# A change to a kernel

A Trainium2 kernel in raw Bass. Each change is traced through the code before it is run; then its result is given, and at the end why.

## The inputs

From the reference program:

~~~python
kernel_name = 'mk_dlrm_tower_d1_rec_r8_78af04'
~~~

The reference program's inputs, by name, type and shape:

~~~text
dense_ctx: float32 [2048, 16]
ids: int32 [2048, 32]
tbl_0: float32 [1000, 64]
tbl_1: float32 [1000, 64]
tbl_2: float32 [12500, 64]
tbl_3: float32 [125000, 64]
tbl_4: float32 [1250, 64]
tbl_5: float32 [125000, 64]
tbl_6: float32 [125000, 64]
tbl_7: float32 [12500, 64]
tbl_8: float32 [1000, 64]
tbl_9: float32 [1250, 64]
tbl_10: float32 [12500, 64]
tbl_11: float32 [12500, 64]
tbl_12: float32 [1250, 64]
tbl_13: float32 [12500, 64]
tbl_14: float32 [1000, 64]
tbl_15: float32 [12500, 64]
tbl_16: float32 [1250, 64]
tbl_17: float32 [1250, 64]
tbl_18: float32 [1000, 64]
tbl_19: float32 [1000, 64]
tbl_20: float32 [1250, 64]
tbl_21: float32 [12500, 64]
tbl_22: float32 [1000, 64]
tbl_23: float32 [1000, 64]
tbl_24: float32 [1250, 64]
tbl_25: float32 [1250, 64]
tbl_26: float32 [12500, 64]
tbl_27: float32 [1000, 64]
tbl_28: float32 [1000, 64]
tbl_29: float32 [1250, 64]
tbl_30: float32 [1000, 64]
tbl_31: float32 [1000, 64]
W_top1: float32 [512, 512]
b_top1: float32 [512]
W_top2: float32 [512, 256]
b_top2: float32 [256]
W_top3: float32 [256, 1]
L0_rec_kernel: float32 [64, 496, 64]
~~~

## The kernel

This version passes the check below.

~~~python
import numpy as np
import concourse.bass as bass
from concourse import mybir
from contextlib import ExitStack
F32 = mybir.dt.float32
F32R = mybir.dt.float32r
U32 = mybir.dt.uint32
ALU = mybir.AluOpType
ACT = mybir.ActivationFunctionType
B = 2048
F = 32
D = 64
H = D // 2
N1, N2 = 512, 256
CTX = 16
NB = 256
NCH = B // NB
BT = NB // 128
GF = 4
NG = F // GF
NP = F // 2
KCOLS = F * (F - 1) // 2 * D
KPIECE = 1024
NPIECE = KCOLS // KPIECE
NZ = 4
XR, PR, UR, ER, SR, WR = 3, 6, 4, 4, 2, 2
LAG = 5
FOLD_EVERY = 2
SELW = 64
LEAVES = (4, 3, 2, 1)
FC = 512
def owner_columns():
    at, col = {}, 0
    for i in range(F):
        for g in [i // GF] + list(range(i // GF)):
            n = min(GF, i - GF * g)
            at[i, g] = (col, n)
            col += 2 * n * H
    return at
class Event:
    def __init__(self, kind, pair, leaf):
        self.kind, self.pair, self.leaf = kind, pair, leaf
        self.owners = {"cross": [(0, 0, 4), (1, 1, 4)], "inner": [(0, 0, 2), (1, 1, 3)],
                       "single": [(0, 1, 1)]}[kind]
def event_plan():
    events = []
    for g in range(NG):
        a, b = 2 * g, 2 * g + 1
        cross = [[Event("cross", m, leaf) for leaf in range(g)] for m in (a, b)]
        inner, single = Event("inner", b, g), Event("single", a, g)
        if g == NG - 1:
            events += cross[0] + [single] + cross[1] + [inner]
        elif g == 5:
            events += cross[0] + [inner, single] + cross[1]
        else:
            events += cross[0] + cross[1] + [inner, single]
    d, inner_slot = 0, {}
    for ev in events:
        if ev.kind != "single":
            ev.slot = d
            d += 1
            if ev.kind == "inner":
                inner_slot[ev.leaf] = ev.slot
    for ev in events:
        if ev.kind == "single":
            ev.slot = inner_slot[ev.leaf]
    assert d == NZ * 16
    return events, inner_slot
EVENTS, INNER_SLOT = event_plan()
NE = len(EVENTS)
NBATCH = NE // 2
SLOTS = NZ * 16
def z_place(slot, owner, k):
    return slot // 16, 32 * (2 * (slot % 2) + owner) + 4 * (slot // 2 % 8) + k
Z_LAST = [max(n // 2 for n, ev in enumerate(EVENTS) if ev.slot // 16 == z) for z in range(NZ)]
assert all(EVENTS[2 * b + 2].slot // 16 == z + 1 for z, b in enumerate(Z_LAST[:-1]))
PREFETCH = [("U", 0, 58), ("U", 1, 60), ("U", 2, 65), ("Q", 0, 66), ("Q", 1, 68)]
PREPS = [("U", 3, 0), ("U", 4, 2), ("U", 5, 3), ("Q", 2, 4)]
for _g in range(3, NG):
    PREPS += [("U", 2 * _g, _g * (_g - 1)), ("U", 2 * _g + 1, _g * (_g - 1) + 2), ("Q", _g, _g * (_g - 1) + 4)]
NPREP = len(PREFETCH) + len(PREPS)
ORDER = {(k, n): i for i, (k, n, _) in enumerate(PREFETCH + PREPS)}
SPLITS = {m: e - 2 for k, m, e in PREPS if k == "U" and m > 3}
SPLITS_NEXT = {0: 56, 1: 58, 2: 63, 3: 70}
MLP_AT = [7, 9, 11, 13, 15, 17, 19]
WEIGHTS_AT = [1, 3, 8, 10, 12, 14]
M1, M2 = N1 // 128, N2 // 128
NMLP = M1 + M2 + 1
FOLDED = [b for b in range(NBATCH) if b % FOLD_EVERY == FOLD_EVERY - 1
          and all(ev.kind == "cross" for ev in EVENTS[2 * b:2 * b + 2])]
NFOLD = len(FOLDED)
LAST_EVENT = {m: max(n for n, ev in enumerate(EVENTS) if ev.pair == m) for m in range(NP)}
LAST_LEAF = {g: max(n for n, ev in enumerate(EVENTS) if ev.leaf == g) for g in range(NG)}
FIRST_EVENT = {m: min(n for n, ev in enumerate(EVENTS) if ev.pair == m) for m in range(NP)}
FIRST_LEAF = {g: min(n for n, ev in enumerate(EVENTS) if ev.leaf == g) for g in range(NG)}
KAT = owner_columns()
def pieces_needed(e):
    end = max(KAT[2 * ev.pair + f, ev.leaf][0] + KAT[2 * ev.pair + f, ev.leaf][1] * H + 128
              for ev in EVENTS[:e + 1] for _, f, _ in ev.owners)
    return min(NPIECE, -(-end // KPIECE))
def pieces_at(e):
    before = 0 if e < 0 else pieces_needed(min(e + 3, NE - 1))
    upto = pieces_needed(min(e + 4, NE - 1)) if e < NE - 1 else NPIECE
    return range(before, upto)
def count(chunk, per_chunk, k):
    return chunk * per_chunk + k
def positive(chunk, per_chunk, k):
    return not isinstance(chunk, int) or count(chunk, per_chunk, k) > 0
def dlrm_tower(nc, dense_t, ids, tables, w1, b1, w2, b2, w3, kmat, ident_in, sel_in, out):
    ids_v = ids.rearrange("(c t p) f -> c p t f", t=BT, p=128)
    dense_v = dense_t.rearrange("f (c b) -> c f b", b=NB)
    out_v = out.rearrange("(c b) o -> c o b", b=NB)
    ctx = ExitStack()
    with ctx:
        def sb(name, shape, dt=F32):
            return ctx.enter_context(nc.sbuf_tensor(name, shape, dt))
        def sem(name):
            return ctx.enter_context(nc.semaphore(name))
        split_k = sb("split_k", [128, KCOLS], F32R)
        leaf_q = sb("leaf_q", [128, NG, 2 * NB])
        emb_hl = sb("emb_hl", [128, UR, 2, NB], F32R)
        emb_lh = sb("emb_lh", [128, UR, 2, NB], F32R)
        rows_hl = sb("rows_hl", [128, 2, BT, 2, 2 * D])
        rows = sb("rows", [128, ER, BT, GF, D])
        prod = sb("prod", [128, PR, 2, 2, NB])
        zs = sb("zs", [128, NZ, NB])
        spare = sb("spare", [128, SR * KPIECE])
        weights = spare[:, 0:WR * NZ * 128].rearrange("p (r k n) -> p r k n", r=WR, k=NZ)
        h1 = spare[:, WR * NZ * 128:].rearrange("p (m b) -> p m b", m=M1)
        sel = sb("sel", [128, len(LEAVES), SELW])
        ident = sb("ident", [128, 128])
        ids_sb = sb("ids_sb", [128, BT, F], U32)
        b1_sb = sb("b1_sb", [128, M1])
        b2_sb = sb("b2_sb", [128, M2])
        w3_sb = sb("w3_sb", [128, M2])
        h2 = zs[:, 0:M2, :]
        y_row = h1[0:1, 0, :]
        tiles = [ctx.enter_context(nc.psum_tensor(f"tile{i}", [128, 2 * FC], F32)) for i in range(XR)]
        zacc = ctx.enter_context(nc.psum_tensor("zacc", [128, FC], F32))
        misc = ctx.enter_context(nc.psum_tensor("misc", [128, FC], F32))
        consts_in = sem("consts_in")
        weights_in = [sem(f"weights_in{i}") for i in range(WR)]
        ids_in = sem("ids_in")
        slot_free = sem("slot_free")
        block_free = sem("block_free")
        row_ready = sem("row_ready")
        gathered = [sem(f"gathered{i}") for i in range(ER)]
        staged = [sem(f"staged{i}") for i in range(SR)]
        k_high = sem("k_high")
        k_low = sem("k_low")
        high_made = sem("high_made")
        low_made = sem("low_made")
        prep_filled = sem("prep_filled")
        prep_kept = sem("prep_kept")
        swapped = [sem(f"swapped{i}") for i in range(UR)]
        tile_done = sem("tile_done")
        mult_done = sem("mult_done")
        folded = sem("folded")
        selected = sem("selected")
        z_kept = sem("z_kept")
        dense_in = sem("dense_in")
        mlp_filled = sem("mlp_filled")
        mlp_kept = sem("mlp_kept")
        out_stored = sem("out_stored")
        block = ctx.enter_context(nc.Block())
        def staging(p):
            return spare[:, (p % SR) * KPIECE:(p % SR + 1) * KPIECE]
        @block.gpsimd
        def _(pool):
            def load_ids(c):
                pool.dma_start(ids_sb[:], ids_v[c]).then_inc(ids_in, 16)
                pool.wait_ge(ids_in, count(c, 16, 16))
            def gather(c, g):
                prev, pg = (c, g - ER) if g >= ER else (c - 1, g - ER + NG)
                if positive(prev, NP, 2 * pg + 2):
                    pool.wait_ge(low_made, count(prev, NP, 2 * pg + 2))
                if positive(prev, NPREP, ORDER["Q", pg] + 1):
                    pool.wait_ge(prep_filled, count(prev, NPREP, ORDER["Q", pg] + 1))
                pool.sem_inc(slot_free, 1)
                for f in range(GF):
                    for t in range(BT):
                        field = GF * g + f
                        pool.indirect_dma_start(
                            rows[:, g % ER, t, f, :], None, tables[field],
                            bass.IndirectOffsetOnAxis(ap=ids_sb[:, t, field:field + 1], axis=0),
                        ).then_inc(gathered[g % ER], 16)
            def chunk(c, last):
                for g in range(2, NG):
                    gather(c, g)
                if not last:
                    for g in range(NG - ER, NG):
                        pool.wait_ge(gathered[g % ER], count(c, 2 * GF * BT * 16, 2 * GF * BT * 16))
                    load_ids(c + 1)
                    gather(c + 1, 0)
                    gather(c + 1, 1)
            load_ids(0)
            gather(0, 0)
            gather(0, 1)
            chunk(0, False)
            with pool.Fori(1, NCH - 1) as c:
                chunk(c, False)
            chunk(NCH - 1, True)
        @block.sync
        def _(sp):
            def stage(p):
                if positive(0, 0, p - SR + 1):
                    sp.wait_ge(k_low, count(0, 0, p - SR + 1))
                src = kmat[:, p * KPIECE:(p + 1) * KPIECE]
                sp.dma_start(staging(p)[0:D], src).then_inc(staged[p % SR], 16)
                sp.dma_start(staging(p)[D:2 * D], src).then_inc(staged[p % SR], 16)
            def swap(c, m):
                sp.wait_ge(prep_kept, count(c, NPREP, ORDER["U", m] + 1))
                s = m % UR
                sp.dma_start(emb_lh[0:D, s].bitcast(F32), emb_hl[D:2 * D, s].bitcast(F32)).then_inc(swapped[s], 16)
                sp.dma_start(emb_lh[D:2 * D, s].bitcast(F32), emb_hl[0:D, s].bitcast(F32)).then_inc(swapped[s], 16)
            def load_dense(c, z):
                sp.wait_ge(z_kept, count(c, NZ, z + 1))
                sp.sem_inc(block_free, 1)
                for g, slot in INNER_SLOT.items():
                    if slot // 16 == z:
                        row = z_place(slot, 0, 3)[1]
                        sp.dma_start(zs[row:row + 33:32, z, :], dense_v[c, 2 * g:2 * g + 2, :]).then_inc(dense_in, 16)
            def load_weights(c, step):
                if step >= WR:
                    sp.wait_ge(mlp_filled, count(c, NMLP, step - WR + 1))
                src = w1[step] if step < M1 else w2[step - M1]
                sp.dma_start(weights[:, step % WR], src).then_inc(weights_in[step % WR], 16)
            def store(c):
                sp.wait_ge(mlp_kept, count(c, NMLP, NMLP))
                sp.sem_inc(row_ready, 1)
                sp.dma_start(out_v[c], y_row).then_inc(out_stored, 16)
            def chunk(c, first, last):
                for e in range(NE):
                    if first:
                        for p in pieces_at(e):
                            if p + SR < NPIECE:
                                stage(p + SR)
                    for kind, m, at in PREPS:
                        if kind == "U" and at == e:
                            swap(c, m)
                    for kind, m, at in PREFETCH:
                        if kind == "U" and at == e and not last:
                            swap(c + 1, m)
                    for z in range(NZ):
                        if e == 2 * Z_LAST[z] + LAG:
                            load_dense(c, z)
                        if e == 2 * Z_LAST[z] + LAG - NE and not first:
                            load_dense(c - 1, z)
                    if e in WEIGHTS_AT and not first:
                        load_weights(c - 1, WEIGHTS_AT.index(e))
                    if e == MLP_AT[-1] and not first:
                        store(c - 1)
            for p in range(SR):
                stage(p)
            sp.dma_start(ident[:], ident_in).then_inc(consts_in, 16)
            sp.dma_start(sel[:], sel_in).then_inc(consts_in, 16)
            sp.dma_start(b1_sb[:], b1).then_inc(consts_in, 16)
            sp.dma_start(b2_sb[:], b2).then_inc(consts_in, 16)
            sp.dma_start(w3_sb[:], w3).then_inc(consts_in, 16)
            for p in pieces_at(-1):
                if p + SR < NPIECE:
                    stage(p + SR)
            for m in range(3):
                swap(0, m)
            chunk(0, True, False)
            sp.wait_ge(k_low, NPIECE)
            with sp.Fori(1, NCH - 1) as c:
                chunk(c, False, False)
            chunk(NCH - 1, False, True)
            load_dense(NCH - 1, NZ - 1)
            for step in range(M1 + M2):
                load_weights(NCH - 1, step)
            store(NCH - 1)
            sp.wait_ge(out_stored, 16 * NCH)
        @block.scalar
        def _(act):
            def k_high_part(p):
                act.wait_ge(staged[p % SR], 32 * (p // SR + 1))
                nc.scalar.copy(split_k[:, p * KPIECE:(p + 1) * KPIECE], staging(p)).then_inc(k_high, 1)
            def high_part(c, m):
                g = m // 2
                act.wait_ge(gathered[g % ER], count(c, 2 * GF * BT * 16, (g // ER + 1) * GF * BT * 16))
                prev, pm = (c, m - 2) if m >= 2 else (c - 1, m - 2 + NP)
                if positive(prev, NPREP, ORDER["U", pm] + 1):
                    act.wait_ge(prep_filled, count(prev, NPREP, ORDER["U", pm] + 1))
                f = GF // 2 * (m % 2)
                nc.scalar.copy(rows_hl[:, m % 2, :, :, 0:D].bitcast(F32R),
                               rows[:, g % ER, :, f:f + 2, :]).then_inc(high_made, 1)
            def keep_prep(c, kind, n):
                act.wait_ge(prep_filled, count(c, NPREP, ORDER[kind, n] + 1))
                if kind == "U":
                    prev, pm = (c, n - UR) if n >= UR else (c - 1, n - UR + NP)
                    if positive(prev, NE, LAST_EVENT[pm] + 1):
                        act.wait_ge(tile_done, count(prev, NE, LAST_EVENT[pm] + 1))
                    nc.scalar.copy(emb_hl[:, n % UR].rearrange("p f b -> p (f b)"), misc[:, :]).then_inc(prep_kept, 1)
                else:
                    if positive(c - 1, NE, LAST_LEAF[n] + 1):
                        act.wait_ge(mult_done, count(c - 1, NE, LAST_LEAF[n] + 1))
                    nc.scalar.copy(leaf_q[:, n], misc[:, :]).then_inc(prep_kept, 1)
            def keep_z(c, z):
                act.wait_ge(selected, count(c, NBATCH, Z_LAST[z] + 1))
                if positive(c, NMLP, 0):
                    act.wait_ge(mlp_filled, count(c, NMLP, 0))
                nc.scalar.copy(zs[:, z, :], zacc[:, 0:NB]).then_inc(z_kept, 1)
            def keep_mlp(c, step):
                act.wait_ge(mlp_filled, count(c, NMLP, step + 1))
                if step < M1:
                    if step == 0:
                        if positive(c, 16, 0):
                            act.wait_ge(out_stored, count(c, 16, 0))
                    nc.scalar.activation(h1[:, step, :], misc[:, 0:NB], ACT.Relu,
                                         bias=b1_sb[:, step:step + 1]).then_inc(mlp_kept, 1)
                elif step < M1 + M2:
                    k = step - M1
                    nc.scalar.activation(h2[:, k, :], misc[:, 0:NB], ACT.Relu,
                                         bias=b2_sb[:, k:k + 1]).then_inc(mlp_kept, 1)
                else:
                    nc.scalar.copy(y_row, misc[0:1, 0:NB]).then_inc(mlp_kept, 1)
            def chunk(c, first, last):
                for e in range(NE):
                    for m, at in SPLITS.items():
                        if at == e:
                            high_part(c, m)
                    for m, at in SPLITS_NEXT.items():
                        if at == e and not last:
                            high_part(c + 1, m)
                    if first:
                        for p in pieces_at(e):
                            k_high_part(p)
                    for z in range(NZ):
                        if e == 2 * Z_LAST[z] + LAG:
                            keep_z(c, z)
                        if e == 2 * Z_LAST[z] + LAG - NE and not first:
                            keep_z(c - 1, z)
                    for kind, n, at in PREPS:
                        if at == e:
                            keep_prep(c, kind, n)
                    for kind, n, at in PREFETCH:
                        if at == e and not last:
                            keep_prep(c + 1, kind, n)
                    if e in MLP_AT and not first:
                        keep_mlp(c - 1, MLP_AT.index(e))
            for p in pieces_at(-1):
                k_high_part(p)
            high_part(0, 0)
            high_part(0, 1)
            keep_prep(0, "U", 0)
            high_part(0, 2)
            keep_prep(0, "U", 1)
            keep_prep(0, "U", 2)
            keep_prep(0, "Q", 0)
            high_part(0, 3)
            keep_prep(0, "Q", 1)
            act.wait_ge(consts_in, 16 * 5)
            chunk(0, True, False)
            with act.Fori(1, NCH - 1) as c:
                chunk(c, False, False)
            chunk(NCH - 1, False, True)
            keep_z(NCH - 1, NZ - 1)
            for step in range(NMLP):
                keep_mlp(NCH - 1, step)
        @block.vector
        def _(dve):
            def k_low_part(p):
                dve.wait_ge(k_high, p + 1)
                part = split_k[D:2 * D, p * KPIECE:(p + 1) * KPIECE]
                nc.vector.tensor_tensor(part, staging(p)[D:2 * D], part.bitcast(F32),
                                        ALU.subtract).then_inc(k_low, 1)
            def low_part(c, m):
                dve.wait_ge(high_made, count(c, NP, m + 1))
                f = GF // 2 * (m % 2)
                nc.vector.tensor_tensor(rows_hl[:, m % 2, :, :, D:2 * D], rows[:, m // 2 % ER, :, f:f + 2, :],
                                        rows_hl[:, m % 2, :, :, 0:D], ALU.subtract).then_inc(low_made, 1)
            def multiply(c, e):
                ev = EVENTS[e]
                n = len(ev.owners)
                if e == FIRST_LEAF[ev.leaf]:
                    dve.wait_ge(prep_kept, count(c, NPREP, ORDER["Q", ev.leaf] + 1))
                if positive(c, NBATCH, (e - PR) // 2 + 1):
                    dve.wait_ge(selected, count(c, NBATCH, (e - PR) // 2 + 1))
                dve.wait_ge(tile_done, count(c, NE, e + 1))
                leaf = leaf_q[:, ev.leaf:ev.leaf + 1, :]
                nc.vector.tensor_tensor(
                    prod[:, e % PR, 0:n].rearrange("p o h b -> p o (h b)"),
                    tiles[e % XR][:, 0:n * FC].rearrange("p (o x) -> p o x", o=n),
                    leaf.to_broadcast([128, n, 2 * NB]) if n > 1 else leaf,
                    ALU.mult).then_inc(mult_done, 1)
            def fold(c, b):
                dve.wait_ge(mult_done, count(c, NE, 2 * b + 2))
                s = 2 * b % PR
                nc.vector.tensor_tensor(prod[:, s:s + 2, :, 0], prod[:, s:s + 2, :, 0], prod[:, s:s + 2, :, 1],
                                        ALU.add).then_inc(folded, 1)
            def chunk(c, first, last):
                for e in range(NE):
                    multiply(c, e)
                    if e // 2 in FOLDED and e % 2:
                        fold(c, e // 2)
                    for m, at in SPLITS.items():
                        if at == e:
                            low_part(c, m)
                    for m, at in SPLITS_NEXT.items():
                        if at == e and not last:
                            low_part(c + 1, m)
                    if first:
                        for p in pieces_at(e):
                            k_low_part(p)
            for p in pieces_at(-1):
                k_low_part(p)
            for m in range(4):
                low_part(0, m)
            chunk(0, True, False)
            with dve.Fori(1, NCH - 1) as c:
                chunk(c, False, False)
            chunk(NCH - 1, False, True)
        @block.tensor
        def _(pe):
            def bilinear(c, e, first):
                ev = EVENTS[e]
                if e == FIRST_EVENT[ev.pair] or ev.kind == "single":
                    pe.wait_ge(prep_kept, count(c, NPREP, ORDER["U", ev.pair] + 1))
                    if positive(c, 32 * NP // UR, 32 * (ev.pair // UR + 1)):
                        pe.wait_ge(swapped[ev.pair % UR], count(c, 32 * NP // UR, 32 * (ev.pair // UR + 1)))
                if first:
                    pe.wait_ge(k_low, pieces_needed(e))
                if positive(c, NE, e - XR + 1):
                    pe.wait_ge(mult_done, count(c, NE, e - XR + 1))
                for o, f, _ in ev.owners:
                    col, n = KAT[2 * ev.pair + f, ev.leaf]
                    for half in range(2):
                        at = col + half * n * H
                        dst = tiles[e % XR][:, o * FC + half * NB:o * FC + (half + 1) * NB]
                        nc.tensor.matmul(dst, split_k[:, at:at + 128], emb_hl[:, ev.pair % UR, f, :],
                                         start=True, stop=False)
                        last = nc.tensor.matmul(dst, split_k[:, at:at + 128], emb_lh[:, ev.pair % UR, f, :],
                                                start=False, stop=True)
                last.then_inc(tile_done, 1)
            def select(c, b):
                pair = [2 * b, 2 * b + 1]
                z = EVENTS[pair[0]].slot // 16
                pe.wait_ge(mult_done, count(c, NE, 2 * b + 2))
                if b == (Z_LAST[z - 1] + 1 if z else 0):
                    if positive(c, NZ, z):
                        pe.wait_ge(z_kept, count(c, NZ, z))
                halves = 2
                if b in FOLDED:
                    halves = 1
                    pe.wait_ge(folded, count(c, NFOLD, FOLDED.index(b) + 1))
                todo = []
                for half in range(halves):
                    for e in pair:
                        ev = EVENTS[e]
                        for o, _, live in ev.owners:
                            todo.append((half, e, o, live))
                for half, e, o, live in todo:
                    ev = EVENTS[e]
                    strip = z_place(ev.slot, o, 0)[1] // 32
                    row = 4 * (ev.slot // 2 % 8) + (2 if ev.kind == "single" else 0)
                    use = [(n, h, oo) for n, x in enumerate(EVENTS) for h in range(1 if n // 2 in FOLDED else 2) for oo, _, _ in x.owners
                           if x.slot // 16 == z and z_place(x.slot, oo, 0)[1] // 32 == strip]
                    key = lambda t: (t[0] // 2, t[1], t[0], t[2])
                    first, final = min(use, key=key), max(use, key=key)
                    last = nc.tensor.matmul(
                        zacc[32 * strip:32 * strip + 32, 0:NB],
                        sel[:, LEAVES.index(live), 32 - row:64 - row], prod[:, e % PR, o, half, :],
                        start=(e, half, o) == first, stop=(e, half, o) == final)
                last.then_inc(selected, 1)
            def prepare(c, kind, n):
                if positive(c, NPREP, ORDER[kind, n]):
                    pe.wait_ge(prep_kept, count(c, NPREP, ORDER[kind, n]))
                if kind == "U":
                    pe.wait_ge(low_made, count(c, NP, n + 1))
                    for f in range(2):
                        for t in range(BT):
                            at = f * NB + t * 128
                            last = nc.tensor.transpose(misc[:, at:at + 128], rows_hl[:, n % 2, t, f, :], ident[:])
                else:
                    pe.wait_ge(gathered[n % ER], count(c, 2 * GF * BT * 16, (n // ER + 1) * GF * BT * 16))
                    for half in range(2):
                        for t in range(BT):
                            at = half * NB + t * 128
                            last = nc.tensor.transpose(misc[:, at:at + 128],
                                                       rows[:, n % ER, t].rearrange("p f d -> p (f d)")[:, half::2],
                                                       ident[:])
                last.then_inc(prep_filled, 1)
            def perceptron(c, step):
                if positive(c, NMLP, step):
                    pe.wait_ge(mlp_kept, count(c, NMLP, step))
                if step < M1 + M2:
                    uses = (M1 + M2) // WR
                    pe.wait_ge(weights_in[step % WR], count(c, 16 * uses, 16 * (step // WR + 1)))
                if step < M1:
                    if step == 0:
                        pe.wait_ge(z_kept, count(c, NZ, NZ))
                        pe.wait_ge(dense_in, count(c, 16 * NG, 16 * NG))
                    for z in range(NZ):
                        last = nc.tensor.matmul(misc[:, 0:NB], weights[:, step % WR, z, :],
                                                zs[:, z, :], start=(z == 0), stop=(z == NZ - 1))
                elif step < M1 + M2:
                    for k in range(M1):
                        last = nc.tensor.matmul(misc[:, 0:NB], weights[:, step % WR, k, :],
                                                h1[:, k, :], start=(k == 0), stop=(k == M1 - 1))
                else:
                    for k in range(M2):
                        last = nc.tensor.matmul(misc[0:1, 0:NB], w3_sb[:, k:k + 1], h2[:, k, :],
                                                start=(k == 0), stop=(k == M2 - 1))
                last.then_inc(mlp_filled, 1)
            def chunk(c, first, last):
                for e in range(NE):
                    bilinear(c, e, first)
                    if e % 2 and e >= LAG:
                        select(c, (e - LAG) // 2)
                    elif e % 2 and not first:
                        select(c - 1, (e - LAG) // 2 + NBATCH)
                    for kind, n, at in PREPS:
                        if at == e:
                            if not first:
                                before = sum(x < e for x in MLP_AT)
                                if positive(c - 1, NMLP, before):
                                    pe.wait_ge(mlp_kept, count(c - 1, NMLP, before))
                            prepare(c, kind, n)
                    for kind, n, at in PREFETCH:
                        if at == e and not last:
                            prepare(c + 1, kind, n)
                    if e in MLP_AT and not first:
                        before = len(PREFETCH) + sum(x <= e for _, _, x in PREPS)
                        if positive(c, NPREP, before):
                            pe.wait_ge(prep_kept, count(c, NPREP, before))
                        perceptron(c - 1, MLP_AT.index(e))
            pe.wait_ge(consts_in, 16 * 5)
            for kind, n, _ in PREFETCH:
                prepare(0, kind, n)
            chunk(0, True, False)
            with pe.Fori(1, NCH - 1) as c:
                chunk(c, False, False)
            chunk(NCH - 1, False, True)
            for b in range(NBATCH - LAG // 2, NBATCH):
                select(NCH - 1, b)
            for step in range(NMLP):
                perceptron(NCH - 1, step)
def layouts():
    def pair_number(j, i):
        return j * (2 * F - j - 1) // 2 + i - j - 1
    col_n, col_e = np.zeros(KCOLS, np.int64), np.zeros(KCOLS, np.int64)
    for (i, g), (col, n) in KAT.items():
        for half in range(2):
            for k in range(n):
                at = col + (half * n + k) * H
                col_n[at:at + H] = pair_number(GF * g + k, i)
                col_e[at:at + H] = 2 * np.arange(H) + half
    w1_row = np.full((128, NZ), -1, np.int64)
    for ev in EVENTS:
        for o, f, live in ev.owners:
            for k in range(live):
                z, row = z_place(ev.slot, o, k + (2 if ev.kind == "single" else 0))
                w1_row[row, z] = pair_number(GF * ev.leaf + k, 2 * ev.pair + f)
    for g, slot in INNER_SLOT.items():
        for o in range(2):
            z, row = z_place(slot, o, 3)
            w1_row[row, z] = F * (F - 1) // 2 + 2 * g + o
    assert sorted(w1_row.ravel()) == list(range(N1))
    sel = np.zeros((128, len(LEAVES), SELW), np.float32)
    for n, live in enumerate(LEAVES):
        for p in range(live * H):
            sel[p, n, 32 + p // H] = 1.0
    return col_n, col_e, w1_row, sel
def kernel(**inputs):
    import concourse.bacc as _bacc
    from concourse.bass_utils import run_bass_kernel_spmd as _run
    col_n, col_e, w1_row, sel = layouts()
    get = lambda name: np.asarray(inputs[name])
    arrays = {
        "dense_t": np.ascontiguousarray(get("dense_ctx").T),
        "ids": np.ascontiguousarray(get("ids")),
        "w1": np.ascontiguousarray(get("W_top1")[w1_row].reshape(128, NZ, M1, 128).transpose(2, 0, 1, 3)),
        "b1": np.ascontiguousarray(get("b_top1").reshape(M1, 128).T),
        "w2": np.ascontiguousarray(get("W_top2").reshape(M1, 128, M2, 128).transpose(2, 1, 0, 3)),
        "b2": np.ascontiguousarray(get("b_top2").reshape(M2, 128).T),
        "w3": np.ascontiguousarray(get("W_top3").reshape(M2, 128).T),
        "kmat": np.ascontiguousarray(get("L0_rec_kernel")[:, col_n, col_e]),
        "ident": np.eye(128, dtype=np.float32),
        "sel": sel,
    }
    for f in range(F):
        arrays[f"tbl_{f}"] = np.ascontiguousarray(get(f"tbl_{f}"))
    nc = _bacc.Bacc("TRN2", target_bir_lowering=False, num_devices=1)
    aps = {}
    for name, a in arrays.items():
        dt = U32 if name == "ids" else mybir.dt.from_np(a.dtype)
        aps[name] = nc.dram_tensor("in_" + name, a.shape, dt, kind="ExternalInput").ap()
    arrays["ids"] = arrays["ids"].view(np.uint32)
    out = nc.dram_tensor("out", (B, 1), F32, kind="ExternalOutput").ap()
    dlrm_tower(nc, aps["dense_t"], aps["ids"], [aps[f"tbl_{f}"] for f in range(F)], aps["w1"], aps["b1"],
               aps["w2"], aps["b2"], aps["w3"], aps["kmat"], aps["ident"], aps["sel"], out)
    r = _run(nc, [{"in_" + name: a for name, a in arrays.items()}], core_ids=[0])
    return r.results[0]["out"]
~~~

## The check

Each version is built for the chip and then run in the instruction-level simulator with its race detector on. The run must end, and the outputs must be finite and agree with the reference within bounds. A version can fail by a data race, a semaphore race, a deadlock, NaN or inf, wrong values, a read of memory that it has not written, or a refusal by the build. The simulator fills memory that was never written with NaN and refuses most reads of bytes that still belong to an earlier tile.

## Change 1, to the kernel above

~~~diff
--- before.py
+++ after.py
@@ -22,6 +22,7 @@
 KCOLS = F * (F - 1) // 2 * D
 KPIECE = 1024
 NPIECE = KCOLS // KPIECE
+POOL_PIECES = range(14, 25)
 NZ = 4
 XR, PR, UR, ER, SR, WR = 3, 6, 4, 4, 2, 2
 LAG = 5
@@ -83,10 +84,11 @@
 SPLITS = {m: e - 2 for k, m, e in PREPS if k == "U" and m > 3}
 SPLITS_NEXT = {0: 56, 1: 58, 2: 63, 3: 70}
 MLP_AT = [7, 9, 11, 13, 15, 17, 19]
+TAIL_WEIGHTS_AT = 50
 WEIGHTS_AT = [1, 3, 8, 10, 12, 14]
 M1, M2 = N1 // 128, N2 // 128
 NMLP = M1 + M2 + 1
-FOLDED = [b for b in range(NBATCH) if b % FOLD_EVERY == FOLD_EVERY - 1
+FOLDED = [b for b in range(NBATCH - LAG // 2) if b % FOLD_EVERY == FOLD_EVERY - 1
           and all(ev.kind == "cross" for ev in EVENTS[2 * b:2 * b + 2])]
 NFOLD = len(FOLDED)
 LAST_EVENT = {m: max(n for n, ev in enumerate(EVENTS) if ev.pair == m) for m in range(NP)}
@@ -102,6 +104,8 @@
     before = 0 if e < 0 else pieces_needed(min(e + 3, NE - 1))
     upto = pieces_needed(min(e + 4, NE - 1)) if e < NE - 1 else NPIECE
     return range(before, upto)
+def pool_pieces(n):
+    return sum(p < n for p in POOL_PIECES)
 def count(chunk, per_chunk, k):
     return chunk * per_chunk + k
 def positive(chunk, per_chunk, k):
@@ -148,6 +152,7 @@
         staged = [sem(f"staged{i}") for i in range(SR)]
         k_high = sem("k_high")
         k_low = sem("k_low")
+        k_low_pool = sem("k_low_pool")
         high_made = sem("high_made")
         low_made = sem("low_made")
         prep_filled = sem("prep_filled")
@@ -159,12 +164,20 @@
         selected = sem("selected")
         z_kept = sem("z_kept")
         dense_in = sem("dense_in")
+        tail_weights_in = sem("tail_weights_in")
         mlp_filled = sem("mlp_filled")
         mlp_kept = sem("mlp_kept")
         out_stored = sem("out_stored")
         block = ctx.enter_context(nc.Block())
         def staging(p):
             return spare[:, (p % SR) * KPIECE:(p % SR + 1) * KPIECE]
+        def tail_bank(step):
+            return [tiles[0][:, 0:FC], tiles[0][:, FC:], tiles[1][:, 0:FC], tiles[1][:, FC:],
+                    misc[:, :], zacc[:, :], tiles[2][:, 0:FC]][step]
+        def tail_weights(step):
+            place = rows[:, step].rearrange("p t f d -> p (t f d)") if step < ER \
+                else rows_hl[:, step - ER].rearrange("p t f d -> p (t f d)")
+            return place.rearrange("p (k n) -> p k n", k=NZ)
         @block.gpsimd
         def _(pool):
             def load_ids(c):
@@ -184,9 +197,17 @@
                             rows[:, g % ER, t, f, :], None, tables[field],
                             bass.IndirectOffsetOnAxis(ap=ids_sb[:, t, field:field + 1], axis=0),
                         ).then_inc(gathered[g % ER], 16)
-            def chunk(c, last):
+            def k_low_part(p):
+                pool.wait_ge(k_high, p + 1)
+                part = split_k[D:2 * D, p * KPIECE:(p + 1) * KPIECE]
+                nc.gpsimd.tensor_tensor(part, staging(p)[D:2 * D], part.bitcast(F32),
+                                        ALU.subtract).then_inc(k_low_pool, 1)
+            def chunk(c, first, last):
                 for g in range(2, NG):
                     gather(c, g)
+                if first:
+                    for p in POOL_PIECES:
+                        k_low_part(p)
                 if not last:
                     for g in range(NG - ER, NG):
                         pool.wait_ge(gathered[g % ER], count(c, 2 * GF * BT * 16, 2 * GF * BT * 16))
@@ -196,15 +217,18 @@
             load_ids(0)
             gather(0, 0)
             gather(0, 1)
-            chunk(0, False)
+            chunk(0, True, False)
             with pool.Fori(1, NCH - 1) as c:
-                chunk(c, False)
-            chunk(NCH - 1, True)
+                chunk(c, False, False)
+            chunk(NCH - 1, False, True)
         @block.sync
         def _(sp):
             def stage(p):
-                if positive(0, 0, p - SR + 1):
-                    sp.wait_ge(k_low, count(0, 0, p - SR + 1))
+                before = p - SR
+                if before in POOL_PIECES:
+                    sp.wait_ge(k_low_pool, pool_pieces(before + 1))
+                elif before >= 0:
+                    sp.wait_ge(k_low, before + 1 - pool_pieces(before + 1))
                 src = kmat[:, p * KPIECE:(p + 1) * KPIECE]
                 sp.dma_start(staging(p)[0:D], src).then_inc(staged[p % SR], 16)
                 sp.dma_start(staging(p)[D:2 * D], src).then_inc(staged[p % SR], 16)
@@ -246,6 +270,11 @@
                             load_dense(c, z)
                         if e == 2 * Z_LAST[z] + LAG - NE and not first:
                             load_dense(c - 1, z)
+                    if e == TAIL_WEIGHTS_AT and last:
+                        sp.wait_ge(prep_filled, count(c, NPREP, NPREP))
+                        for step in range(M1 + M2):
+                            src = w1[step] if step < M1 else w2[step - M1]
+                            sp.dma_start(tail_weights(step), src).then_inc(tail_weights_in, 16)
                     if e in WEIGHTS_AT and not first:
                         load_weights(c - 1, WEIGHTS_AT.index(e))
                     if e == MLP_AT[-1] and not first:
@@ -263,13 +292,11 @@
             for m in range(3):
                 swap(0, m)
             chunk(0, True, False)
-            sp.wait_ge(k_low, NPIECE)
+            sp.wait_ge(k_low, NPIECE - len(POOL_PIECES))
             with sp.Fori(1, NCH - 1) as c:
                 chunk(c, False, False)
             chunk(NCH - 1, False, True)
             load_dense(NCH - 1, NZ - 1)
-            for step in range(M1 + M2):
-                load_weights(NCH - 1, step)
             store(NCH - 1)
             sp.wait_ge(out_stored, 16 * NCH)
         @block.scalar
@@ -302,20 +329,20 @@
                 if positive(c, NMLP, 0):
                     act.wait_ge(mlp_filled, count(c, NMLP, 0))
                 nc.scalar.copy(zs[:, z, :], zacc[:, 0:NB]).then_inc(z_kept, 1)
-            def keep_mlp(c, step):
+            def keep_mlp(c, step, bank):
                 act.wait_ge(mlp_filled, count(c, NMLP, step + 1))
                 if step < M1:
                     if step == 0:
                         if positive(c, 16, 0):
                             act.wait_ge(out_stored, count(c, 16, 0))
-                    nc.scalar.activation(h1[:, step, :], misc[:, 0:NB], ACT.Relu,
+                    nc.scalar.activation(h1[:, step, :], bank[:, 0:NB], ACT.Relu,
                                          bias=b1_sb[:, step:step + 1]).then_inc(mlp_kept, 1)
                 elif step < M1 + M2:
                     k = step - M1
-                    nc.scalar.activation(h2[:, k, :], misc[:, 0:NB], ACT.Relu,
+                    nc.scalar.activation(h2[:, k, :], bank[:, 0:NB], ACT.Relu,
                                          bias=b2_sb[:, k:k + 1]).then_inc(mlp_kept, 1)
                 else:
-                    nc.scalar.copy(y_row, misc[0:1, 0:NB]).then_inc(mlp_kept, 1)
+                    nc.scalar.copy(y_row, bank[0:1, 0:NB]).then_inc(mlp_kept, 1)
             def chunk(c, first, last):
                 for e in range(NE):
                     for m, at in SPLITS.items():
@@ -339,7 +366,7 @@
                         if at == e and not last:
                             keep_prep(c + 1, kind, n)
                     if e in MLP_AT and not first:
-                        keep_mlp(c - 1, MLP_AT.index(e))
+                        keep_mlp(c - 1, MLP_AT.index(e), misc[:, :])
             for p in pieces_at(-1):
                 k_high_part(p)
             high_part(0, 0)
@@ -358,7 +385,7 @@
             chunk(NCH - 1, False, True)
             keep_z(NCH - 1, NZ - 1)
             for step in range(NMLP):
-                keep_mlp(NCH - 1, step)
+                keep_mlp(NCH - 1, step, tail_bank(step))
         @block.vector
         def _(dve):
             def k_low_part(p):
@@ -393,7 +420,7 @@
             def chunk(c, first, last):
                 for e in range(NE):
                     multiply(c, e)
-                    if e // 2 in FOLDED and e % 2:
+                    if e // 2 in FOLDED and e % 2 and not first:
                         fold(c, e // 2)
                     for m, at in SPLITS.items():
                         if at == e:
@@ -403,7 +430,8 @@
                             low_part(c + 1, m)
                     if first:
                         for p in pieces_at(e):
-                            k_low_part(p)
+                            if p not in POOL_PIECES:
+                                k_low_part(p)
             for p in pieces_at(-1):
                 k_low_part(p)
             for m in range(4):
@@ -421,7 +449,10 @@
                     if positive(c, 32 * NP // UR, 32 * (ev.pair // UR + 1)):
                         pe.wait_ge(swapped[ev.pair % UR], count(c, 32 * NP // UR, 32 * (ev.pair // UR + 1)))
                 if first:
-                    pe.wait_ge(k_low, pieces_needed(e))
+                    n = pool_pieces(pieces_needed(e))
+                    pe.wait_ge(k_low, pieces_needed(e) - n)
+                    if n:
+                        pe.wait_ge(k_low_pool, n)
                 if positive(c, NE, e - XR + 1):
                     pe.wait_ge(mult_done, count(c, NE, e - XR + 1))
                 for o, f, _ in ev.owners:
@@ -434,7 +465,7 @@
                         last = nc.tensor.matmul(dst, split_k[:, at:at + 128], emb_lh[:, ev.pair % UR, f, :],
                                                 start=False, stop=True)
                 last.then_inc(tile_done, 1)
-            def select(c, b):
+            def select(c, b, folds=True):
                 pair = [2 * b, 2 * b + 1]
                 z = EVENTS[pair[0]].slot // 16
                 pe.wait_ge(mult_done, count(c, NE, 2 * b + 2))
@@ -442,9 +473,9 @@
                     if positive(c, NZ, z):
                         pe.wait_ge(z_kept, count(c, NZ, z))
                 halves = 2
-                if b in FOLDED:
+                if b in FOLDED and folds:
                     halves = 1
-                    pe.wait_ge(folded, count(c, NFOLD, FOLDED.index(b) + 1))
+                    pe.wait_ge(folded, count(c - 1, NFOLD, FOLDED.index(b) + 1))
                 todo = []
                 for half in range(halves):
                     for e in pair:
@@ -455,7 +486,7 @@
                     ev = EVENTS[e]
                     strip = z_place(ev.slot, o, 0)[1] // 32
                     row = 4 * (ev.slot // 2 % 8) + (2 if ev.kind == "single" else 0)
-                    use = [(n, h, oo) for n, x in enumerate(EVENTS) for h in range(1 if n // 2 in FOLDED else 2) for oo, _, _ in x.owners
+                    use = [(n, h, oo) for n, x in enumerate(EVENTS) for h in range(1 if n // 2 in FOLDED and folds else 2) for oo, _, _ in x.owners
                            if x.slot // 16 == z and z_place(x.slot, oo, 0)[1] // 32 == strip]
                     key = lambda t: (t[0] // 2, t[1], t[0], t[2])
                     first, final = min(use, key=key), max(use, key=key)
@@ -508,7 +539,7 @@
                 for e in range(NE):
                     bilinear(c, e, first)
                     if e % 2 and e >= LAG:
-                        select(c, (e - LAG) // 2)
+                        select(c, (e - LAG) // 2, not first)
                     elif e % 2 and not first:
                         select(c - 1, (e - LAG) // 2 + NBATCH)
                     for kind, n, at in PREPS:
@@ -533,10 +564,38 @@
             with pe.Fori(1, NCH - 1) as c:
                 chunk(c, False, False)
             chunk(NCH - 1, False, True)
-            for b in range(NBATCH - LAG // 2, NBATCH):
-                select(NCH - 1, b)
-            for step in range(NMLP):
-                perceptron(NCH - 1, step)
+            c, z = NCH - 1, NZ - 1
+            def first_layer(step, blocks):
+                for k in blocks:
+                    last = nc.tensor.matmul(tail_bank(step)[:, 0:NB], tail_weights(step)[:, k, :], zs[:, k, :],
+                                            start=(k == 0), stop=(k == z))
+                return last
+            for b in range(NBATCH - LAG // 2, NBATCH - 1):
+                select(c, b)
+            pe.wait_ge(tail_weights_in, 16 * (M1 + M2))
+            pe.wait_ge(z_kept, count(c, NZ, z))
+            pe.wait_ge(dense_in, count(c, 16 * NG, 16 * sum(slot // 16 < z for slot in INNER_SLOT.values())))
+            pe.wait_ge(mult_done, count(c, NE, NE - 2))
+            first_layer(0, range(z))
+            first_layer(1, range(z))
+            select(c, NBATCH - 1)
+            first_layer(2, range(z))
+            first_layer(3, range(z))
+            pe.wait_ge(z_kept, count(c, NZ, NZ))
+            pe.wait_ge(dense_in, count(c, 16 * NG, 16 * NG))
+            for step in range(M1):
+                first_layer(step, [z]).then_inc(mlp_filled, 1)
+            for step in range(M1, M1 + M2):
+                for k in range(M1):
+                    pe.wait_ge(mlp_kept, count(c, NMLP, k + 1))
+                    last = nc.tensor.matmul(tail_bank(step)[:, 0:NB], tail_weights(step)[:, k, :], h1[:, k, :],
+                                            start=(k == 0), stop=(k == M1 - 1))
+                last.then_inc(mlp_filled, 1)
+            for k in range(M2):
+                pe.wait_ge(mlp_kept, count(c, NMLP, M1 + k + 1))
+                last = nc.tensor.matmul(tail_bank(NMLP - 1)[0:1, 0:NB], w3_sb[:, k:k + 1], h2[:, k, :],
+                                        start=(k == 0), stop=(k == M2 - 1))
+            last.then_inc(mlp_filled, 1)
 def layouts():
     def pair_number(j, i):
         return j * (2 * F - j - 1) // 2 + i - j - 1
~~~

### Trace

1. The hunks, in order.
- `POOL_PIECES = range(14, 25)`: 11 of the 31 pieces of `split_k`.
- `TAIL_WEIGHTS_AT = 50`. `FOLDED` is limited to b < 34.
- `pool_pieces(n)` counts Pool pieces below n.
- Semaphores `k_low_pool` and `tail_weights_in`.
- `tail_bank` (all six halves' space except tiles[2]'s second half, plus `misc` and `zacc`) and `tail_weights` (`rows`, `rows_hl`).
- Pool: `k_low_part` after the gathers of chunk 0.
- SP: `stage` waits on one of two semaphores; tail weights loaded at e=50 of the last chunk; the old tail `load_weights` removed; `k_low` wait of 20.
- ACT: `keep_mlp` takes a bank.
- DVE: no fold in chunk 0, no Pool pieces.
- PE: two waits for pieces, `select` with `folds`, `folded` counted from chunk 1, a new tail.

2. Piece counts. KCOLS = 496*64 = 31744, so NPIECE = 31. DVE makes 0..13 and 25..30, which is 20 pieces. In `stage(p)`, `before = p - 2`. For p=15, before=13: `k_low` >= 14. For p=16, before=14: `k_low_pool` >= 1. For p=26, before=24: `k_low_pool` >= 11. For p=27, before=25: `k_low` >= 26-11 = 15, and piece 25 is DVE's 15th. For p=30, before=28: 18, the 18th. The counts match. Each semaphore has one incrementing engine.

3. Is the `spare` area free when chunk 1 loads weights into it? SP waits `k_low` >= 20 before its loop, and `stage(26)` already made SP wait for all 11 Pool pieces. Both sets of readers are covered. The ACT writes to `h1` follow `mlp_filled`, which follows `weights_in`, which follows those waits. Closed.

4. Pool operands. `nc.gpsimd.tensor_tensor(part, staging(p)[D:2 * D], part.bitcast(F32), ...)` is SBUF only, 64 partitions from 64, the same shapes and types as on DVE. The Trainium skill's GPSIMD page bars PSUM only, and none is used; elementwise work there is merely slower. Its warning about consecutive Pool instructions concerns a read across cores of the previous output; each piece here is separate columns, and each core reads its own partitions. `pool.wait_ge(k_high, p + 1)` orders ACT's write of `part`, and the staged DMA through ACT's own wait. Closed.

5. Can Pool's new position deadlock chunk 0? Pool must finish `gather(0, 7)` first: pg=3, `low_made` >= 8 and Q3 filled, at event 10. Field i starts at column 32*i*(i-1). Piece 14 starts at column 14336, inside field 21 (13440..14784), so it belongs to pair 10, group 5, whose events start at 5*6=30. ACT reaches it near e=26, well past 10. No cycle at the start.

6. At the other end: event 56 (pair 14, leaf 0) uses field 29 at column 25984+64 = 26048, ending at 26048+128+128 = 26304, so 26 pieces are needed. The events up to 55 end at 24192 at most, so 24. Thus `pieces_at(52)` = 24, 25. ACT makes high piece 24 at e=52; Pool then makes piece 24, waits the old gathers, reloads ids and issues `gather(1, 0)`. ACT needs that only at `SPLITS_NEXT[0]` = 56. `gather(1, 0)` and `gather(1, 1)` need Q4 and Q5 (events 16 and 24). PE at event 56 waits `k_low` >= 26-11 = 15 and `k_low_pool` >= 11; DVE makes piece 25 at e=52. No cycle.

7. Folds. Chunk 0: DVE skips them, PE runs `select(0, b, False)` with two halves. Chunk c>=1 waits `count(c - 1, NFOLD, ...)`, and DVE's folds begin at chunk 1: the counts agree. Batches 34 and 35 of chunk 0 run within chunk 1 with `folds=True`; neither is in FOLDED (b=34 is even, 35 lies outside the range and contains an inner event).
Do `first` and `final` disagree between the two settings? Keys sort by batch first, so a strip's first and last batch are the same. Only h within that batch could differ, and the call for that batch uses its own setting; for 34 and 35 both settings give h in {0,1}. Closed.

8. Tail weights, first suspicion: are `rows` and `rows_hl` still in use at SP's e=50? SP waits `prep_filled` >= 8*NPREP. The last chunk has no prefetch, so this count is Q7 of chunk 7, at PE event 46. Every U preparation waits `low_made`, which follows ACT's and DVE's reads of `rows`; every Q waits its `gathered`. PE's own transposes end before the increment, as TensorE matmuls complete in order. No split for a next chunk is issued. SP's earlier swap of U15 is at e=44, so the wait cannot hold it up. Closed.
Shapes: BT*GF*D = 512 and BT*2*128 = 512, both viewed as 4 x 128, equal to `w1[step]` and `w2[step]`. Six DMAs of 16 and a wait for 96: the full sum, as the Trainium skill's DMA page requires.

9. PSUM banks in the tail. Events 69, 70, 71 use tiles 0, 1, 2. `first_layer(0)` and `(1)` write tiles[0]; `pe.wait_ge(mult_done, count(c, NE, NE - 2))` is 70 events, so event 69 has been read. `first_layer(2)` and `(3)` write tiles[1] after `select(c, 35)`, which waits for 72. DVE may read tiles[1] or tiles[2] during the first pair, in other banks. tiles[2] is used for the last step, after 72. The first layer's open groups lie each in its own bank, as FC floats are 2 KiB; the start at k=0 therefore clears no other group.

10. `misc` for step 4: did ACT finish its Q7 read? DVE's multiply of leaf 7 waits that `prep_kept`, and PE waited for 72 multiplies; ACT's later `mlp_kept` covers it too. `zacc` for step 5: PE waited `z_kept` = 32, after ACT's copy. ACT reads bank s only after `mlp_filled` s+1, and PE writes none of these banks again. Closed.

11. `zs` for blocks 0..2: waits `z_kept` >= 31 and `dense_in` >= 7*128 + 16*(inner slots below 48). Could a z=3 dense DMA fill that count early? `load_dense(7, 3)` waits `z_kept` 32, which needs `selected` of batch 35, issued by PE after this wait. Not possible. Nor is it a cycle: keep_z and load_dense for z=2 depend on earlier selects only. Block 3 waits for 32 and the full 128.

12. MLP counts: `mlp_filled` gets 4 + 2 + 1 = 7; ACT waits 49+1..49+7. PE waits `mlp_kept` k+1 for each `h1[:, k]`, and M1+k+1 for `h2`. `h2` overwrites `zs` blocks 0 and 1 only after `mlp_filled` 5, after all first-layer reads. `y_row` overwrites `h1[0]` after step 6, when the second layer has read it. `h1` first written after `out_stored` 112. SP's store waits 56. Closed.

13. No failing place was found. The riskiest access is the tail weights' DMA over `rows` and `rows_hl`, closed by `sp.wait_ge(prep_filled, count(c, NPREP, NPREP))`; next is tiles[0], closed by the `NE - 2` wait. The remaining doubt is the builder's acceptance of the float32r output on Pool, on which the Trainium skill does not say. The forecast is a pass.

Verdict before the run: it passes the check (chance of passing: 88 in 100).

### Result

The version failed with a data race.

~~~text
RaceCondition: Serialization hazard (Pool instruction with Q7 core 4 reading SBUF partitions 64-79 then Pool instruction with Q7 core 0 reading SBUF partitions 64-79): the earlier instruction completes at semaphore $110 >= 256 and engine Pool has only waited for $110 >= 128 when the current instruction issues; two Q7 cores both reading, or both writing, the same 16 SBUF partitions at the same time can corrupt data and hang the Pool engine (seen on trn2 hardware). Make the Pool engine wait for the earlier instruction's completion before it issues the current one.
Earlier instruction:
I-261 :  PL DMACopy out=[dt.float32@rows_set+1984:[[2048, 128], [1, 64]]] in=[dt.float32@in_tbl_31_set:[[64, 1000], [1, 64]], dt.uint32@ids_sb_set+63:[[64, 128], [1, 1]], R[Pool_last_index_259]] queue=qPoolDynamic mode=Copy oob_is_err=True cce_op=AluOpType.bypass single_packet=False ant_dge_precooked=False  update:S[gathered3]+=16
Current instruction:
I-263 :  PL TensorTensor wait:S[k_high]>=15 out=[dt.float32r@split_k_set+2045952:[[31744, 64], [1, 1024]]] in=[dt.float32@spare_set+131072:[[2048, 64], [1, 1024]], dt.float32@split_k_set+2045952:[[31744, 64], [1, 1024]]] op=AluOpType.subtract  update:S[k_low_pool]++1
~~~

## Trying a fix

The message pairs I-261, the last gather of `gather(0, 7)` (`tbl_31`, reading `ids_sb`), with I-263, Pool's piece 14. `ids_sb` starts at partition 0, so core 4 reads 64-79. The operands `[D:2 * D]` start at 64, so there core 0 reads them. Slot 3 gets 4*2*16 = 128 from group 3 and reaches 256 with group 7; Pool knows only 128. The new loop `for p in POOL_PIECES:` set this off, and step 4 wrongly said that each core reads its own partitions. Groups 4 to 6 have the same gap on `gathered0` to `gathered2`, so all four need 256. The reverse slip follows the loop: `gather(1, 0)` reads `ids_sb` without Pool awaiting its own `k_low_pool`. Waits around the loop cover both directions and keep the pieces on Pool.

~~~diff
--- before.py
+++ after.py
@@ -207,6 +207,9 @@
                     gather(c, g)
                 if first:
+                    for slot in range(ER):
+                        pool.wait_ge(gathered[slot], 2 * GF * BT * 16)
                     for p in POOL_PIECES:
                         k_low_part(p)
+                    pool.wait_ge(k_low_pool, len(POOL_PIECES))
                 if not last:
                     for g in range(NG - ER, NG):
~~~

All four slots stand at 256 once chunk 0's gathers end, and the next increments come only after these waits. The wait for 11 covers all Pool pieces before ids are reloaded. Neither wait needs later Pool work: the gathers are already issued, and piece 24 needs ACT at event 52, before ACT wants `gather(1, 0)` at 56. A deadlock is therefore unlikely. The larger risk is a fault in the new tail or in the float32r output that the first message hid. Chance of passing: 87 in 100.

The patched version passed the check.

The pass confirms that the patch cures the fault with real completion waits; the patched version was not run on a chip. The text before the run was wrong that groups 4 to 6 have the same gap. In `high_part`, ACT waits for 256 on `gathered0`, `gathered1` and `gathered2` at events 10, 18 and 28, before it makes piece 14 at event 29, so Pool's `k_high` wait for 15 already follows those gathers. Only group 7, on `gathered3`, was open, and the other three waits of the loop are redundant. No run tested the wait on `k_low_pool` alone, so its need is argued, not shown. The price is overlap: in chunk 0 the pieces no longer run beside the gathers' last transfers. The wait on `k_low_pool` stands before `load_ids(1)`. By the same argument it could stand just before `gather(1, 0)`, which no run tried.

## Why change 1 failed

The check's rule is that two Q7 cores must not both read, or both write, the same 16 partitions at once, and that issue order on Pool does not finish a gather. Before the change Pool had no compute instruction. Its gathers all took 128-partition offsets from partition 0, so each block of 16 partitions kept one core. A chip could be harmed: the hazard is real on trn2.

The trace in hindsight. Step 4 assumed that core k always serves partitions 16k to 16k+15, although the operands begin at `D`, which is 64. It also compared Pool pieces only with one another, and took the GPSIMD page's warning, which speaks of reading a previous output, for the whole hazard between cores. It did not look at the neighbour before the first piece, `gather(c, g)`.

The printed code showed the different start partitions. It also showed chunk 0's full waits on `gathered` standing after the pieces. Steps 5 and 6 walked this same Pool sequence only for deadlock.

Step 5 also misplaces piece 14. Field 21's columns for leaf 3 start at 14272, and 14272 + 128 + 128 = 14528, so 15 pieces are first needed at event 33. ACT therefore makes piece 14 at e=29 rather than near e=26. The step's conclusion is unaffected.

To carry over. When instructions on the Pool queue, gathers included, have operands that start at different partitions, count the Q7 cores from each operand's start partition. Where two cores would both read, or both write, the same 16 partitions, look for a wait on the earlier instruction's full completion, in both directions.
